# A change to a kernel

A Trainium2 kernel in Tile. Each change is traced through the code before it is run; then its result is given, and at the end why.

## The inputs

From the reference program:

~~~python
kernel_name = 'mk_conv_attn_hybrid_d2_conv_nhwc128_b553b7'
def setup_inputs(seed: int = 0):
    np.random.seed(seed)
    _w = jnp.asarray
    def _rec_inputs():
        import jax
        import jax.numpy as jnp
        _gk = jax.random.key(seed)
        x = 7.22e-05 + 1 * jax.random.normal(jax.random.fold_in(_gk, 1), (16, 64, 64, 128), jnp.float32)
        return x
    x = _rec_inputs()
    def _L0_conv_setup():
        import jax, jax.numpy as jnp
        import numpy as np
        from jax import lax
        B, H, W_DIM, C = (16, 64, 64, 128)
        KH, KW = (3, 3)
        key = jax.random.key(seed)
        k1, k2 = jax.random.split(key)
        x = jax.random.normal(k1, (B, H, W_DIM, C), dtype=jnp.float32)
        W = jax.random.normal(k2, (KH, KW, C, 2 * C), dtype=jnp.float32) * 0.05
        b = jnp.zeros((2 * C,), dtype=jnp.float32)
        return {'x': x, 'W': W, 'b': b}
    _L0_conv_all = _L0_conv_setup()
    _L0_conv_in = {k: v for k, v in _L0_conv_all.items() if k in ('W', 'b', )}
    del _L0_conv_all
    def _L1_attn_setup():
        import jax, jax.numpy as jnp
        import numpy as np
        DIM = 128
        NUM_HEADS = 8
        key = jax.random.key(seed)
        ks = jax.random.split(key, 5)
        B, L, C = (4, 16384, DIM)
        x = jax.random.normal(ks[0], (B, L, C), dtype=jnp.float32)
        w_qkv = jax.random.normal(ks[1], (C, 3 * C), dtype=jnp.float32) * C ** (-0.5)
        b_qkv = jax.random.normal(ks[2], (3 * C,), dtype=jnp.float32) * 0.02
        w_proj = jax.random.normal(ks[3], (C, C), dtype=jnp.float32) * C ** (-0.5)
        b_proj = jax.random.normal(ks[4], (C,), dtype=jnp.float32) * 0.02
        return {'x': x, 'w_qkv': w_qkv, 'b_qkv': b_qkv, 'w_proj': w_proj, 'b_proj': b_proj}
    _L1_attn_all = _L1_attn_setup()
    _L1_attn_in = {k: v for k, v in _L1_attn_all.items() if k in ('w_qkv', 'b_qkv', 'w_proj', 'b_proj', )}
    del _L1_attn_all
    def _L1_ffn_setup():
        import jax, jax.numpy as jnp
        import numpy as np
        B, S, D, E, H, O, K = (512, 2048, 128, 64, 512, 128, 8)
        key = jax.random.key(seed)
        k0, k1, k2, k3 = jax.random.split(key, 4)
        x = jax.random.normal(k0, (B, S, D), dtype=jnp.float32)
        gate_w = jax.random.normal(k1, (E, D), dtype=jnp.float32) * (1.0 / np.sqrt(D))
        gate_b = jnp.zeros((E,), dtype=jnp.float32)
        weight1 = jax.random.uniform(k2, (E, D + 1, H), dtype=jnp.float32, minval=-1.0, maxval=1.0) * (1.0 / np.sqrt(D + 1))
        weight2 = jax.random.uniform(k3, (E, H + 1, O), dtype=jnp.float32, minval=-1.0, maxval=1.0) * (1.0 / np.sqrt(H + 1))
        return {'x': x, 'gate_w': gate_w, 'gate_b': gate_b, 'weight1': weight1, 'weight2': weight2}
    _L1_ffn_all = _L1_ffn_setup()
    _L1_ffn_in = {k: v for k, v in _L1_ffn_all.items() if k in ('gate_w', 'gate_b', 'weight1', 'weight2', )}
    del _L1_ffn_all
    return {
        "x": x,
        "L0_conv_W": _L0_conv_in["W"],
        "L0_conv_b": _L0_conv_in["b"],
        "L1_attn_w_qkv": _L1_attn_in["w_qkv"],
        "L1_attn_b_qkv": _L1_attn_in["b_qkv"],
        "L1_attn_w_proj": _L1_attn_in["w_proj"],
        "L1_attn_b_proj": _L1_attn_in["b_proj"],
        "L1_ffn_gate_w": _L1_ffn_in["gate_w"],
        "L1_ffn_gate_b": _L1_ffn_in["gate_b"],
        "L1_ffn_weight1": _L1_ffn_in["weight1"],
        "L1_ffn_weight2": _L1_ffn_in["weight2"],
    }
~~~

## The kernel

This version passes the check below. Parts that the changes do not touch are left out, as marked.

~~~python
from contextlib import ExitStack
import concourse.bass as bass
import concourse.tile as tile
from concourse import mybir
from concourse.bass import ds
from concourse.masks import make_identity
from concourse._compat import with_exitstack
F32 = mybir.dt.float32
BF16 = mybir.dt.bfloat16
I32 = mybir.dt.int32
AF = mybir.ActivationFunctionType
ALU = mybir.AluOpType
AX = mybir.AxisListType
PSUM = bass.MemoryType.PSUM
DRAM = bass.MemoryType.DRAM
P = 128
B, IMG, C = 16, 64, 128
NPIX = IMG * IMG
NCH = 8
SW = IMG // NCH
CHW = NPIX // NCH
NA = CHW // P
HEADS, HD = 8, 16
E, FF = 64, 512
NH = NA * HEADS
STEPS = 32
# ... lines 27 to 32 stand in the diff
PREP_AT = [150, 154, 158, 162, 168, 182, 186, 190]
HUGE = -3.0e38
def bcast(ap, axis, n):
    shape = list(ap.shape)
    return ap.unsqueeze(axis).to_broadcast(shape[:axis] + [n] + shape[axis:])
def at_image(ap, b):
    return ap[b : b + 1] if isinstance(b, int) else ap[ds(b, 1)]
def window(k):
    return min(max(SW * k - int(REACH), 0), IMG - WIN)
@with_exitstack
def conv_attn_moe_kernel(
    ctx: ExitStack,
    tc: tile.TileContext,
    x: bass.AP,
# ... lines 47 to 57 left out
):
    nc = tc.nc
    dram = ctx.enter_context(tc.tile_pool(name="dram", bufs=1, space=DRAM))
    t2_d = dram.tile([B, NPIX, C], F32, name="t2_d")
    wt_d = dram.tile([B, E, NPIX], F32, name="wt_d")
    oe_d = dram.tile([B, E, C], F32, name="oe_d")
    const = ctx.enter_context(tc.tile_pool(name="const", bufs=1))
# ... lines 65 to 67 left out
    with ExitStack() as s:
        Images(s, tc, x, conv_w, conv_b, w_qkv, b_qkv, w_proj, b_proj, gate_w, gate_b,
               dram, t2_d, wt_d, pooled).run()
# ... lines 71 to 74 left out
class Plan:
    def __init__(self):
        self.slots = {}
    def add(self, slot, fn):
        self.slots.setdefault(slot, []).append(fn)
    def emit(self, slot):
        for fn in self.slots.get(slot, ()):
            fn()
    def emit_all(self):
        for slot in sorted(self.slots):
            self.emit(slot)
    def take(self, other, lo, hi, shift):
        for slot in sorted(other.slots):
            if lo <= slot < hi:
                for fn in other.slots[slot]:
                    self.add(slot + shift, fn)
class Images:
    def __init__(self, ctx, tc, x, conv_w, conv_b, w_qkv, b_qkv, w_proj, b_proj, gate_w, gate_b,
                 dram, t2_d, wt_d, pooled):
        self.tc, self.nc, self.x = tc, tc.nc, x
        self.t2_d, self.wt_d, self.pooled = t2_d, wt_d, pooled
# ... lines 96 to 104 stand in the diff
        self.ps_c = ctx.enter_context(tc.tile_pool(name="ps_c", bufs=1, space=PSUM))
        ps_a = ctx.enter_context(tc.tile_pool(name="ps_a", bufs=1, space=PSUM))
        self.acc = ps_a.tile([P, CHW], F32, name="acc")
        def keep(shape, name, dtype=F32):
            return cp.tile(shape, dtype, name=name)
        self.ident = ident = keep([P, P], "ident")
        make_identity(nc, ident)
        self.big = keep([P, NPIX], "big")
        self.wconv = wconv = keep([P, 9, 2, C], "wconv")
        wraw = self.big[:, : 9 * 2 * C].rearrange("p (t o) -> p t o", t=9)
        nc.sync.dma_start(wraw, conv_w.rearrange("kh kw c o -> c (kh kw) o"))
        for s in range(2):
            nc.vector.tensor_copy(wconv[:, :, s, :], wraw[:, :, s::2])
        self.cb = keep([P, 2], "cb")
        nc.sync.dma_start(self.cb, conv_b.rearrange("(c s) -> c s", s=2))
        self.wqkv = keep([P, 3 * C], "wqkv")
        nc.sync.dma_start(self.wqkv, w_qkv)
        self.bqkv = keep([P, 3, C], "bqkv")
        nc.sync.dma_start(self.bqkv, b_qkv.rearrange("(s c) -> s c", s=3).partition_broadcast(P))
        self.wproj = keep([P, C], "wproj")
        nc.sync.dma_start(self.wproj, w_proj)
        self.bproj = keep([P, C], "bproj")
        nc.sync.dma_start(self.bproj, b_proj.partition_broadcast(P))
        graw = keep([E, C], "graw")
# ... lines 129 to 132 left out
        gps = self.bank("gps")[:, 0, :E]
        nc.tensor.transpose(gps, graw, ident[:E, :E])
        nc.vector.tensor_copy(self.gate, gps)
        self.half = keep([P, NA], "half")
        nc.vector.memset(self.half, -0.5)
        self.one = keep([P, 1], "one")
        nc.vector.memset(self.one, 1.0)
        grp = keep([P, 32], "grp")
        nc.vector.tensor_reduce(grp, ident.rearrange("p (g k) -> p g k", k=4), AX.X, ALU.add)
        self.avg = keep([P, P], "avg")
        nc.vector.tensor_scalar(
            self.avg.rearrange("p (g k) -> p g k", k=4), bcast(grp, 2, 4), 0.25, None, ALU.mult
        )
# ... lines 146 to 174 stand in the diff
        nc.gpsimd.memset(pad[:, IMG + 1, :], 0.0)
        nc.gpsimd.memset(pad[:, 1 : IMG + 1, 0], 0.0)
        nc.gpsimd.memset(pad[:, 1 : IMG + 1, IMG + 1], 0.0)
        self.cd = keep([P, 2, CHW], "cd")
        self.pc = keep([P, 3, 2, CHW], "pc", BF16)
        self.farthest = keep([P, 2], "farthest")
        nc.vector.memset(self.farthest, 0.0)
        self.xl = keep([P, NA, C], "xl")
        self.gst = keep([P, NCH, nc.vector.BN_STATS_DIM], "gst")
        self.gmv = keep([P, 4], "gmv")
        self.xres = [keep([P, NA, C], f"xres{i}") for i in range(2)]
        self.t1 = [keep([P, NA, C], f"t1{i}") for i in range(2)]
        self.tr = [keep([P, CHW], f"tr{i}") for i in range(2)]
# ... lines 188 to 193 stand in the diff
        self.den = keep([P, NH, HD], "den")
        self.att = keep([P, NH, HD], "att")
        self.sc = [keep([P, 4, HD, HD], f"sc{i}") for i in range(2)]
        self.ev = keep([P, 4, HD, HD], "ev")
        self.logits = keep([E, NPIX], "logits")
        self.top8 = keep([E, 8], "top8")
        self.ntop = keep([E, 1], "ntop")
        self.ssum = keep([E, NCH], "ssum")
        self.rsum = keep([E, 1], "rsum")
        self.pool_sum = keep([P, E], "pool_sum")
    def bank(self, name):
        return self.bcp.tile([P, 2, 512], F32, name=name, tag="bc")
    def prep(self, b, turns, slot, norm_slot):
        nc, plan, st = self.nc, Plan(), {}
        xt = at_image(self.x, b).rearrange("b r w c -> (b r w) c").rearrange(
            "(t a p) c -> t p a c", a=NA, p=P)
        def load(t):
            nc.sync.dma_start(self.xl, xt[t])
        def turn(t):
            st["ps"] = self.bank("xps")
            for a in range(NA):
                nc.tensor.transpose(st["ps"][:, 0, P * a : P * (a + 1)], self.xl[:, a, :], self.ident)
        def stats(t):
            v = self.big[:, CHW * t : CHW * (t + 1)]
            nc.scalar.copy(v, st["ps"][:, 0, :])
            nc.vector.bn_stats(self.gst[:, t, :], v)
        for t, at in enumerate(turns):
            plan.add(at - 3, lambda t=t: load(t))
            plan.add(at + 0.5, lambda t=t: turn(t))
            plan.add(at + 1, lambda t=t: stats(t))
# ... lines 224 to 226 left out
        def group2():
            st["ps"] = self.bank("gps")[:, 0, :]
            nc.tensor.matmul(st["ps"][:, 0:2], self.avg, gmv[:, 0:2], start=True, stop=True)
        def group3():
            nc.vector.tensor_copy(gmv[:, 2:4], st["ps"][:, 0:2])
            nc.vector.tensor_tensor(gmv[:, 0:1], gmv[:, 0:1], gmv[:, 2:3], ALU.subtract)
            nc.vector.tensor_tensor(gmv[:, 1:2], gmv[:, 0:1], gmv[:, 0:1], ALU.mult)
        def group4():
            st["ps"] = self.bank("gps")[:, 0, :]
            nc.tensor.matmul(st["ps"][:, 0:1], self.avg, gmv[:, 1:2], start=True, stop=True)
        def group5():
            nc.vector.scalar_tensor_tensor(
                gmv[:, 3:4], st["ps"][:, 0:1], GN_EPS, gmv[:, 3:4], ALU.add, ALU.add
            )
            nc.gpsimd.tensor_tensor(gmv[:, 3:4], gmv[:, 3:4], self.half[:, 0:1], ALU.pow)
        for i, fn in enumerate((group1, group2, group3, group4, group5)):
            plan.add(slot + i + 0.5 * (i % 2), fn)
        def normalize(t):
            nc.vector.tensor_scalar(
                self.pad[:, 1 + 8 * t : 9 + 8 * t, 1 : 1 + IMG],
# ... lines 247 to 267 stand in the diff
            if t == 0:
                st["ps"] = self.ps_c.tile([P, CHW], F32, name="cps", tag="c")
            kh, kw = divmod(t, 3)
            nc.tensor.matmul(
                st["ps"], self.wconv[:, t, s, :],
                self.pad[:, kh + par : kh + par + 63 : 2, kw + 16 * col : kw + 16 * col + 16],
                start=(t == 0), stop=(t == 8),
            )
        def coords(s):
            ps, hs = st["ps"], slice(256 * s, 256 * (s + 1))
            off = ps.rearrange("p (r w t) -> p t r w", w=SW, t=2)
            cd = self.cd[:, :, hs].rearrange("p t (r w) -> p t r w", w=SW)
            cb = self.cb[:, s : s + 1]
            nc.vector.scalar_tensor_tensor(
                cd[:, 0], off[:, 0], cb, bcast(self.iot[:, 32 * s : 32 * (s + 1)], 2, SW),
                ALU.add, ALU.add,
            )
            nc.vector.scalar_tensor_tensor(
                cd[:, 1], off[:, 1], cb, bcast(self.iot[:, SW * k : SW * (k + 1)], 1, 32),
                ALU.add, ALU.add,
            )
            far = self.sm.tile([P, 1], F32, name="far")
            nc.vector.tensor_reduce(far, ps, AX.X, ALU.max, apply_absolute_value=True)
            nc.vector.tensor_tensor(
                self.farthest[:, s : s + 1], self.farthest[:, s : s + 1], far, ALU.max
# ... lines 293 to 302 stand in the diff
            nc.scalar.copy(self.pc[:, 1], self.cd)
# ... lines 304 to 314 stand in the diff
                plan.add(slot + 10 * s + t + 0.5, lambda s=s, t=t: tap(s, t))
            plan.add(slot + 10 * s + 9, lambda s=s: coords(s))
# ... lines 317 to 378 stand in the diff
        def stats():
            for a in range(NA):
                st = self.sm.tile([P, nc.vector.BN_STATS_DIM], F32, name="ln_st")
                nc.vector.bn_stats(st, src[:, a, :])
# ... lines 383 to 396 stand in the diff
            v = at_image(ap, b)
            if len(v.shape) == 4:
                v = v.rearrange("b r w c -> b (r w) c")
            return v.rearrange("b (r q h a) c -> (b q) r h (a c)", r=IMG, q=NCH, h=2)[k]
        def copy(ap, t, load):
            for h in range(2):
                at, rows = strip(ap)[:, h], t.rearrange("(r h) a c -> r h (a c)", h=2)[:, h]
                nc.sync.dma_start(*((rows, at) if load else (at, rows)))
        def add(rel, fn):
            plan.add(slot + rel, fn)
        xres, t1 = self.xres[k % 2], self.t1[k % 2]
        add(-6, lambda: copy(self.x, xres, True))
        add(0, lambda: nc.scalar.copy(self.tr[0], self.acc))
        def first():
            st["ps"] = self.bank("mps")
            for a in range(NA):
                nc.tensor.transpose(
                    st["ps"][:, 0, P * a : P * (a + 1)], self.tr[0][:, a::NA], self.ident
                )
        add(1.5, first)
# ... lines 417 to 419 left out
        self.layer_norm(t1, self.xln, plan, slot + 2)
        def turn(src, name):
            st["ps"] = self.bank(name)
            for a in range(NA):
                nc.tensor.transpose(st["ps"][:, 0, P * a : P * (a + 1)], src[:, a, :], self.ident)
        xlnT = self.tr[1].rearrange("d (a p) -> d a p", a=NA)
        add(4.5, lambda: turn(self.xln, "lps"))
        add(5, lambda: nc.scalar.copy(self.tr[1], st["ps"][:, 0, :]))
        def qkv_mm(i):
            st["q", i] = self.bank("qps")
            for a in range(2):
                nc.tensor.matmul(st["q", i][:, a, : 3 * C], xlnT[:, 2 * i + a, :], self.wqkv,
                                 start=True, stop=True)
        def qkv_add(i):
            nc.vector.tensor_tensor(
                self.qkv[:, :, 2 * i : 2 * i + 2, :].rearrange("p s a c -> p a s c"),
                st["q", i][:, :, : 3 * C].rearrange("p a (s c) -> p a s c", s=3),
                bcast(self.bqkv, 1, 2), ALU.add,
# ... lines 438 to 445 left out
        def ends():
            nc.scalar.mul(qa, qa, C ** -0.5)
            nc.vector.tensor_reduce(self.kmm[:, 0, :], ka, AX.X, ALU.max)
            nc.vector.tensor_reduce(self.kmm[:, 1, :], ka, AX.X, ALU.min)
        def scores():
            nc.gpsimd.tensor_tensor(top, qa, bcast(self.kmm[:, 0, :], 2, HD), ALU.mult)
            nc.gpsimd.tensor_tensor(den, qa, bcast(self.kmm[:, 1, :], 2, HD), ALU.mult)
# ... lines 453 to 455 left out
        add(12, lambda: nc.gpsimd.tensor_tensor(t1, t1, bcast(self.bproj, 1, NA), ALU.add))
        def score(i):
            hs, sc = slice(4 * i, 4 * (i + 1)), self.sc[i % 2]
            nc.gpsimd.tensor_tensor(sc, bcast(qa[:, hs], 3, HD), bcast(ka[:, hs], 2, HD), ALU.mult)
            nc.gpsimd.tensor_tensor(sc, sc, bcast(top[:, hs], 3, HD), ALU.subtract)
        def weigh(i):
            hs = slice(4 * i, 4 * (i + 1))
            nc.gpsimd.tensor_tensor(self.ev, self.sc[i % 2], bcast(va[:, hs], 2, HD), ALU.mult)
        ng = NH // 4
        begin = [13 + (21 * i) // 8 for i in range(ng + 1)]
        for i in range(ng + 1):
# ... lines 467 to 477 left out
            if i % 4 == 3:
                hs = slice(4 * (i - 3), 4 * (i + 1))
                add(begin[i] + 4, lambda hs=hs: nc.vector.reciprocal(den[:, hs], den[:, hs]))
        rel = begin[ng] + 3
        add(rel, lambda: nc.vector.tensor_tensor(att, att, den, ALU.mult))
        atf = att.rearrange("p (a h) d -> p a (h d)", a=NA)
        attT = self.tr[0].rearrange("d (a p) -> d a p", a=NA)
        add(rel + 2.5, lambda: turn(atf, "ops"))
        add(rel + 3, lambda: nc.scalar.copy(self.tr[0], st["ps"][:, 0, :]))
        def proj():
            st["ps"] = self.bank("pps")
            for a in range(NA):
                nc.tensor.matmul(st["ps"][:, 0, P * a : P * (a + 1)], attT[:, a, :], self.wproj,
                                 start=True, stop=True)
        def second():
            v = t1.rearrange("p a c -> p (a c)")
            nc.vector.tensor_tensor(v, st["ps"][:, 0, :], v, ALU.add)
            copy(self.t2_d, t1, False)
        add(rel + 4.5, proj)
        add(rel + 5, second)
        self.layer_norm(t1, self.xln, plan, slot + rel + 6)
# ... lines 499 to 502 left out
        xinT = self.tr[1].rearrange("d (p a) -> d p a", a=NA)
        add(rel + 9, lambda: nc.scalar.copy(
            xinT, st["ps"][:, 0, :].rearrange("d (a p) -> d p a", a=NA)))
        def gate():
            st["ps"] = self.bank("gps")
            nc.tensor.matmul(st["ps"][:E, 0, :], self.gate, self.tr[1], start=True, stop=True)
        add(rel + 10.5, gate)
        add(rel + 11, lambda: nc.scalar.activation(
            self.logits[:, CHW * k : CHW * (k + 1)], st["ps"][:E, 0, :], AF.Identity,
            bias=self.gb))
        return plan
    def tail(self, b, slot, turns):
        nc, plan, st = self.nc, Plan(), {}
        logits, mark = self.logits, self.big[:E]
        def best():
            nc.vector.max(self.top8, logits)
            nc.vector.tensor_scalar(self.ntop, self.top8[:, 0:1], -1.0, None, ALU.mult)
        def expo(k):
            ks = slice(CHW * k, CHW * (k + 1))
            nc.scalar.activation(
                logits[:, ks], logits[:, ks], AF.Exp, bias=self.ntop,
                accum_out=self.ssum[:, k : k + 1],
            )
        def choose(k):
            ks = slice(CHW * k, CHW * (k + 1))
            nc.vector.scalar_tensor_tensor(
                mark[:, ks], mark[:, ks], HUGE, logits[:, ks], ALU.is_le, ALU.mult
# ... lines 530 to 533 left out
        def scale(k):
            ks = slice(CHW * k, CHW * (k + 1))
            nc.vector.tensor_scalar(mark[:, ks], mark[:, ks], self.rsum, None, ALU.mult)
        plan.add(slot, best)
        plan.add(slot + 2, lambda: nc.vector.match_replace(mark, self.top8, logits, HUGE))
        for k in range(NCH):
            plan.add(slot + 4 + k, lambda k=k: expo(k))
            plan.add(slot + 5 + k, lambda k=k: choose(k))
            plan.add(slot + 14 + k, lambda k=k: scale(k))
        plan.add(slot + 13, total)
        plan.add(slot + 22, lambda: nc.sync.dma_start(
            at_image(self.wt_d, b).rearrange("b e n -> (b e) n"), mark))
        def load(k):
            nc.sync.dma_start(
                self.xl.rearrange("p a c -> p (a c)"),
                at_image(self.xin_d, b).rearrange("b n p f -> (b n) p f")[k])
        def turn(k):
            st["ps"] = self.bank("wps")
            for a in range(NA):
                nc.tensor.transpose(
                    st["ps"][:, 0, E * a : E * (a + 1)],
                    mark[:, CHW * k + a : CHW * (k + 1) : NA], self.ident[:E, :E],
                )
        def copy(k):
            st["wt"] = self.sm.tile([P, NA * E], F32, name="wtT", bufs=1)
            nc.scalar.copy(st["wt"], st["ps"][:, 0, : NA * E])
        def add(k):
            st["ps"] = self.bank("pacc")
            for a in range(NA):
                nc.tensor.matmul(
                    st["ps"][:, 0, :E], self.xl[:, a, :], st["wt"][:, E * a : E * (a + 1)],
                    start=(a == 0), stop=(a == NA - 1),
                )
        def keep(k):
            if k == 0:
                nc.vector.tensor_copy(self.pool_sum, st["ps"][:, 0, :E])
            else:
                nc.vector.tensor_tensor(self.pool_sum, st["ps"][:, 0, :E], self.pool_sum, ALU.add)
            if k == NCH - 1:
                nc.vector.tensor_copy(
                    self.pooled[:, :, b : b + 1] if isinstance(b, int)
                    else self.pooled[:, :, ds(b, 1)], self.pool_sum.unsqueeze(2))
        for k in range(NCH):
            for at, fn in ((-2, load), (0.5, turn), (1, copy), (2.5, add), (3, keep)):
                plan.add(turns[k] + at, lambda fn=fn, k=k: fn(k))
        return plan
    def image(self, b, before, following):
        plan = Plan()
        if before:
            for k in (6, 7):
                plan.take(self.tokens(b - 1, k, STEPS * (k + 1) + 5), SLOTS, 2 * SLOTS, -SLOTS)
            plan.take(self.tail(b - 1, 54, TAIL_AT), 0, SLOTS, 0)
# ... lines 586 to 599 stand in the diff
        with tc.manual_schedule():
            self.prep(0, range(3, 67, 8), 80, 90).emit_all()
            for t in range(8):
                self.load_rows(t)
            self.conv(0, 0).emit_all()
            self.image(0, False, True)
        with tc.For_i(1, B - 1, 1) as b:
            with tc.manual_schedule():
                self.image(b, True, True)
        with tc.manual_schedule():
            self.image(B - 1, True, False)
            last = Plan()
            for k in (6, 7):
                last.take(self.tokens(B - 1, k, STEPS * (k + 1) + 5), SLOTS, 2 * SLOTS, -SLOTS)
            last.take(self.tail(B - 1, 54, TAIL_AT), 0, SLOTS, 0)
            last.emit_all()
        self.general()
    def general(self):
        tc, nc = self.tc, self.nc
        far, cb = self.farthest, self.cb
        bias = self.sm.tile([P, 2], F32, name="bias")
        nc.vector.tensor_reduce(
            bias, cb.unsqueeze(2), AX.X, ALU.max, apply_absolute_value=True)
        nc.vector.tensor_tensor(far, far, bias, ALU.add)
        worst = self.sm.tile([P, 1], F32, name="worst")
        nc.vector.tensor_reduce(worst, far, AX.X, ALU.max)
        ps = self.bank("fps")[0:1, 0, :P]
        nc.tensor.transpose(ps, worst, self.ident)
        most = self.sm.tile([1, 1], F32, name="most")
        nc.vector.tensor_reduce(most, ps, AX.X, ALU.max)
        nc.vector.tensor_scalar(most, most, REACH, None, ALU.is_gt)
        flag = self.sm.tile([1, 1], I32, name="flag")
        nc.vector.tensor_copy(flag, most)
        over = nc.values_load(flag[0:1, 0:1], min_val=0, max_val=1)
        with tc.If(over > 0):
            red2 = self.ev.rearrange("p a b c -> p (a b c)")
            with tc.For_i(0, B, 1) as b:
                with tc.manual_schedule():
                    self.prep(b, range(3, 67, 8), 80, 90).emit_all()
                    for t in range(8):
                        self.load_rows(t)
# ... lines 641 to 684 stand in the diff
    hp = ctx.enter_context(tc.tile_pool(name="exph", bufs=2))
    pp = ctx.enter_context(tc.tile_pool(name="expp", bufs=2, space=PSUM))
    nf = FF // P
    for e0 in range(0, E, EG):
        es = slice(e0, e0 + EG)
        w1 = wp.tile([P, EG, FF], F32, name="w1")
        nc.sync.dma_start(w1, weight1[es, 0:C, :].rearrange("e d f -> d e f"))
        b1 = wp.tile([1, EG, FF], F32, name="b1")
        nc.sync.dma_start(b1, weight1[es, C : C + 1, :].rearrange("e d f -> d e f"))
        w2 = wp.tile([P, EG, nf, C], F32, name="w2")
        for e in range(EG):
            nc.scalar.dma_start(
                w2[:, e], weight2[e0 + e, 0:FF, :].rearrange("(n f) o -> f n o", f=P)
            )
        b2 = wp.tile([1, EG, C], F32, name="b2")
        nc.scalar.dma_start(b2, weight2[es, FF : FF + 1, :].rearrange("e f o -> f e o"))
        hps = pp.tile([P, EG, nf, B], F32, name="hps")
        for e in range(EG):
            for n in range(nf):
                fs = slice(P * n, P * (n + 1))
# ... lines 705 to 708 left out
        h = hp.tile([P, EG, nf, B], F32, name="h")
        nc.scalar.activation(h, hps, AF.Gelu)
        yps = pp.tile([B, EG, C], F32, name="yps")
        for e in range(EG):
            for n in range(nf):
                nc.tensor.matmul(yps[:, e, :], h[:, e, n, :], w2[:, e, n, :],
                                 start=(n == 0), stop=False)
            nc.tensor.matmul(yps[:, e, :], ones[0:1, :], b2[:, e, :], start=False, stop=True)
        y = hp.tile([B, EG, C], F32, name="y")
        nc.vector.tensor_copy(y, yps)
        nc.sync.dma_start(oe_d[:, es, :], y)
def combine(ctx, tc, t2_d, wt_d, oe_d, out):
    nc = tc.nc
    lp = ctx.enter_context(tc.tile_pool(name="cmb", bufs=3))
    pp = ctx.enter_context(tc.tile_pool(name="cmbp", bufs=4, space=PSUM))
    def strips(image):
        return image.rearrange("(r q h a) c -> r h q (a c)", r=IMG, q=NCH, h=2)
    for b in range(B):
        wt = lp.tile([E, NPIX], F32, name="wt")
        nc.scalar.dma_start(wt, wt_d[b])
        oe = lp.tile([E, C], F32, name="oe")
        nc.scalar.dma_start(oe, oe_d[b])
        t2 = lp.tile([P, NCH, NA, C], F32, name="t2c")
        rows = t2.rearrange("(r h) q a c -> r h q (a c)", h=2)
        for h in range(2):
            nc.sync.dma_start(rows[:, h], strips(t2_d[b])[:, h])
        for k in range(NCH):
            ops = pp.tile([P, NA, C], F32, name="cops")
            for a in range(NA):
                nc.tensor.matmul(ops[:, a, :], wt[:, CHW * k + a : CHW * (k + 1) : NA], oe,
                                 start=True, stop=True)
            nc.vector.tensor_tensor(t2[:, k], t2[:, k], ops, ALU.add)
        for h in range(2):
            nc.sync.dma_start(strips(out[b].rearrange("r w c -> (r w) c"))[:, h], rows[:, h])
_INS = ['x', 'L0_conv_W', 'L0_conv_b', 'L1_attn_w_qkv', 'L1_attn_b_qkv', 'L1_attn_w_proj',
        'L1_attn_b_proj', 'L1_ffn_gate_w', 'L1_ffn_gate_b', 'L1_ffn_weight1', 'L1_ffn_weight2']
_OUTS = [((B, IMG, IMG, C), 'float32')]
def kernel(**inputs):
# ... lines 747 to 753 left out
    for name in _INS:
        a = _np.ascontiguousarray(inputs[name])
        arrays[f"in_{name}_dram"] = a
        args.append(nc.dram_tensor(f"in_{name}_dram", a.shape, _mybir.dt.from_np(a.dtype), kind="ExternalInput").ap())
    for i, (shape, dtype) in enumerate(_OUTS):
        dt = _mybir.dt.from_np(_np.dtype(dtype))
        args.append(nc.dram_tensor(f"out_{i}_dram", shape, dt, kind="ExternalOutput").ap())
# ... lines 761 to 765 left out
~~~

## The check

Each version is built for the chip and then run in the instruction-level simulator with its race detector on. The run must end, and the outputs must be finite and agree with the reference within bounds. A version can fail by a data race, a semaphore race, a deadlock, NaN or inf, wrong values, a read of memory that it has not written, or a refusal by the build. The simulator fills memory that was never written with NaN and refuses most reads of bytes that still belong to an earlier tile. Tile gives a tile its slot at its first write; tiles of one tag take their slots in the order in which the code first writes them, while other ready work may be reordered; a deadlock over slots is found when the kernel is built.

## Change 1, to the kernel above

~~~diff
--- before.py
+++ after.py
@@ -27,6 +27,8 @@
 SLOTS = NCH * STEPS
 WIN = 32
 REACH = 12.0
+NSEG = (IMG // 2 + int(REACH)) * SW
+SEG0 = CHW - NSEG
 GN_EPS, LN_EPS = 1e-5, 1e-5
 EG = 4
 TAIL_AT = [86, 91, 96, 101, 115, 120, 125, 131]
@@ -96,9 +98,10 @@
         nc = tc.nc
         self.xn_d = dram.tile([C, IMG, IMG], F32, name="xn_d")
         self.xin_d = dram.tile([B, NCH, P, NA * C], F32, name="xin_d")
+        self.pc_d = dram.tile([C, 3, 2, CHW], BF16, name="pc_d")
         self.cp = cp = ctx.enter_context(tc.tile_pool(name="imgc", bufs=1))
-        self.hat = ctx.enter_context(tc.tile_pool(name="hat", bufs=3))
-        self.prp = ctx.enter_context(tc.tile_pool(name="prp", bufs=5))
+        self.hat = ctx.enter_context(tc.tile_pool(name="hat", bufs=1))
+        self.prp = ctx.enter_context(tc.tile_pool(name="prp", bufs=6))
         self.sm = ctx.enter_context(tc.tile_pool(name="sm", bufs=2))
         self.bcp = ctx.enter_context(tc.tile_pool(name="bcp", bufs=2, space=PSUM))
         self.ps_y = ctx.enter_context(tc.tile_pool(name="ps_y", bufs=2, space=PSUM))
@@ -146,29 +149,46 @@
         self.iot = keep([P, IMG], "iot")
         nc.gpsimd.iota(self.iot, [[1, IMG]], base=0, channel_multiplier=0,
                        allow_small_or_imprecise_dtypes=True)
-        self.sel = keep([97, 32, IMG], "sel", BF16)
-        self.selw = keep([97, 32, WIN], "selw", BF16)
-        for t in range(3):
-            ps = slice(32 * t, 32 * (t + 1))
-            nc.vector.tensor_copy(self.sel[ps], bcast(ident[ps, ps], 2, IMG))
-            for a in range(2):
-                chs = slice(32 * t + 16 * a, 32 * t + 16 * (a + 1))
-                nc.vector.tensor_copy(
-                    self.selw[ps].rearrange("p (t a h) n -> p t a h n", a=2, h=2)[:, :, a],
-                    bcast(ident[ps, chs].rearrange("p (t h) -> p t h", h=2), 3, WIN),
+        sgn = keep([P, IMG], "sgn", BF16)
+        nc.vector.memset(sgn[:, : IMG // 2], -1.0)
+        nc.vector.memset(sgn[:, IMG // 2 :], 1.0)
+        srow = keep([1, IMG], "srow")
+        nc.vector.tensor_scalar(
+            srow[:, : IMG // 2], self.iot[0:1, : IMG // 2], 1.0, None, ALU.add)
+        nc.vector.tensor_scalar(
+            srow[:, IMG // 2 :], self.iot[0:1, IMG // 2 :], -1.0, 1.0, ALU.mult, ALU.add)
+        srow16 = keep([1, IMG], "srow16", BF16)
+        nc.vector.tensor_copy(srow16, srow)
+        id16 = keep([16, 16], "id16", BF16)
+        nc.vector.tensor_copy(id16, ident[:16, :16])
+        ones16 = keep([1, 16], "ones16", BF16)
+        nc.vector.memset(ones16, 1.0)
+        pat = keep([P, 16], "pat", BF16)
+        nc.vector.memset(pat, 0.0)
+        for a in range(2):
+            for t in range(3):
+                nc.sync.dma_start(pat[64 * a + 16 * t : 64 * a + 16 * (t + 1)], id16)
+            nc.sync.dma_start(pat[64 * a + 48 : 64 * a + 49], ones16)
+            nc.sync.dma_start(sgn[64 * a + 48 : 64 * a + 49], srow16)
+        self.pat, self.sgn = pat, sgn
+        self.sel = keep([P, 8, 2, 2, 32], "sel", BF16)
+        for s in range(2):
+            for h in range(2):
+                nc.vector.tensor_tensor(
+                    self.sel[:, :, s, h], bcast(pat[:, h::2], 2, 32),
+                    bcast(sgn[:, 32 * s : 32 * (s + 1)], 1, 8), ALU.mult,
                 )
-        for sel, n in ((self.sel, IMG), (self.selw, WIN)):
-            nc.vector.tensor_scalar(
-                sel[96:97], bcast(self.iot[96:97, :n], 1, 32), -1.0, None, ALU.mult
-            )
-        self.parts = [keep([97, 4, 2, CHW], f"parts{i}", BF16) for i in range(2)]
+        self.selw = [keep([P, 8, 2 * WIN], f"selw{i}", BF16) for i in range(2)]
+        self.parts = [keep([P, 4, 2, CHW], f"parts{i}", BF16) for i in range(2)]
         for t in self.parts:
-            nc.vector.memset(t[96:97], 1.0)
-        self.red = keep([P, 8, 32], "red")
-        nc.vector.memset(self.red, 0.0)
-        rflat = self.red.rearrange("p t m -> p (t m)")
-        for u in range(4):
-            nc.vector.memset(rflat[32 * u : 32 * (u + 1), 16 * (u // 2) + u % 2 :: 34], -1.0)
+            nc.vector.memset(t, 1.0)
+        self.red = [keep([P, 8, 32], f"red{o}") for o in range(2)]
+        for o in range(2):
+            nc.vector.memset(self.red[o], 0.0)
+            rflat = self.red[o].rearrange("p t m -> p (t m)")
+            for u in range(4):
+                nc.vector.memset(
+                    rflat[32 * u : 32 * (u + 1), 16 * (u // 2 ^ o) + u % 2 :: 34], 1.0)
         self.xr = [keep([P, 8, IMG], f"xr{t}") for t in range(8)]
         self.pad = pad = keep([P, IMG + 2, IMG + 2], "pad")
         nc.gpsimd.memset(pad[:, 0, :], 0.0)
@@ -188,6 +208,7 @@
         self.xln = keep([P, NA, C], "xln")
         self.mv = keep([P, NA, 2], "mv")
         self.rstd = keep([P, NA], "rstd")
+        self.shift = keep([P, NA], "shift")
         self.qkv = keep([P, 3, NA, C], "qkv")
         self.kmm = keep([P, 2, NH], "kmm")
         self.top = keep([P, NH, HD], "top")
@@ -247,21 +268,46 @@
                 self.big[:, CHW * t : CHW * (t + 1)].rearrange("p (i j) -> p i j", j=IMG),
                 gmv[:, 2:3], gmv[:, 3:4], ALU.subtract, ALU.mult,
             )
-        def store(t):
-            rs = slice(32 * t, 32 * (t + 1))
-            nc.sync.dma_start(
-                self.xn_d[:, rs, :], self.pad[:, 1 + 32 * t : 33 + 32 * t, 1 : 1 + IMG]
-            )
+        pin = self.pad[:, 1 : 1 + IMG, 1 : 1 + IMG]
+        big = self.big.rearrange("p (i j) -> p i j", j=IMG)
+        mid = IMG // 2
+        def along(s):
+            if s == 0:
+                nc.vector.tensor_tensor(
+                    big[:, :, : mid - 1], pin[:, :, : mid - 1], pin[:, :, 1:mid], ALU.subtract)
+                nc.scalar.copy(big[:, :, mid - 1 : mid + 1], pin[:, :, mid - 1 : mid + 1])
+            else:
+                nc.vector.tensor_tensor(
+                    big[:, :, mid + 1 :], pin[:, :, mid + 1 :], pin[:, :, mid : IMG - 1],
+                    ALU.subtract)
+        def down(r):
+            st = self.xl.rearrange("p a c -> p (a c)").rearrange("p (i j) -> p i j", j=IMG)
+            lo, hi = 8 * r, 8 * (r + 1)
+            if r == 3:
+                nc.vector.tensor_tensor(
+                    st[:, :7], big[:, lo : hi - 1], big[:, lo + 1 : hi], ALU.subtract)
+                nc.scalar.copy(st[:, 7], big[:, hi - 1])
+            elif r == 4:
+                nc.vector.tensor_tensor(
+                    st[:, 1:], big[:, lo + 1 : hi], big[:, lo : hi - 1], ALU.subtract)
+                nc.scalar.copy(st[:, 0], big[:, lo])
+            else:
+                d = 1 if r < 4 else -1
+                nc.vector.tensor_tensor(
+                    st, big[:, lo:hi], big[:, lo + d : hi + d], ALU.subtract)
+            nc.sync.dma_start(self.xn_d[:, lo:hi, :], st)
         for t in range(NCH):
-            plan.add(norm_slot + t, lambda t=t: normalize(t))
-        for t in range(2):
-            plan.add(norm_slot + 4 + 4 * t, lambda t=t: store(t))
+            plan.add(norm_slot + t // 2, lambda t=t: normalize(t))
+            plan.add(norm_slot + 6 + 2 * t, lambda t=t: down(t))
+        for s in range(2):
+            plan.add(norm_slot + 4 + s, lambda s=s: along(s))
         return plan
     def load_rows(self, t):
-        src = self.xn_d.rearrange("(m t h) i j -> t h i m j", t=8, h=2)
-        for h in range(2):
-            self.nc.sync.dma_start(self.xr[t][64 * h : 64 * (h + 1)], src[t, h])
-    def conv(self, k, slot, first=0):
+        src = self.xn_d.rearrange("(m t h) (s i) j -> t s h i m j", t=8, h=2, s=2)
+        for q in range(4):
+            self.nc.sync.dma_start(
+                self.xr[t][32 * q : 32 * (q + 1)], src[t, q // 2, q % 2])
+    def conv(self, k, slot):
         nc, plan, st = self.nc, Plan(), {}
         par, col = divmod(k, 4)
         def tap(s, t):
@@ -293,10 +339,11 @@
             )
         def clip():
             nc.vector.tensor_scalar(self.cd, self.cd, 0.0, float(IMG - 1), ALU.max, ALU.min)
-            if first:
-                nc.vector.tensor_scalar(
-                    self.cd[:, 1], self.cd[:, 1], float(first), None, ALU.subtract
-                )
+            nc.gpsimd.tensor_tensor(
+                self.selw[k % 2].rearrange("p t (h j) -> p (t h) j", h=2),
+                bcast(self.pat, 2, WIN),
+                bcast(self.sgn[:, window(k) : window(k) + WIN], 1, 16), ALU.mult,
+            )
             nc.scalar.copy(self.pc[:, 0], self.cd)
         def part2():
             nc.vector.tensor_tensor(self.cd, self.cd, self.pc[:, 0], ALU.subtract)
@@ -304,11 +351,14 @@
         def part3():
             nc.vector.tensor_tensor(self.pc[:, 2], self.cd, self.pc[:, 1], ALU.subtract)
         def spread():
-            to = self.parts[k % 2]
-            for m in range(4):
+            nc.sync.dma_start(self.pc_d, self.pc)
+            src = self.pc_d.rearrange("(m a c) p s n -> a p c m (s n)", m=4, a=2)
+            for a in range(2):
                 for t in range(3):
+                    at = 64 * a + 16 * t
                     nc.sync.dma_start(
-                        to[32 * t : 32 * (t + 1), m], self.pc[32 * m : 32 * (m + 1), t]
+                        self.parts[k % 2][at : at + 16].rearrange("c m s n -> c m (s n)"),
+                        src[a, t],
                     )
         for s in range(2):
             for t in range(9):
@@ -317,62 +367,88 @@
         for i, fn in enumerate((clip, part2, part3, spread)):
             plan.add(slot + 20 + i, fn)
         return plan
+    def ramps(self, out, src):
+        self.nc.scalar.activation(out, src, AF.Relu, bias=self.one, scale=-1.0)
+        return self.nc.scalar.activation(out, out, AF.Relu, bias=self.one, scale=-1.0)
     def sample(self, plan, after):
         nc = self.nc
-        rows, cols, prods = {}, {}, {}
-        for i in range(SLOTS + 3):
+        rows, cols, prods, ys = {}, {}, {}, {}
+        behind = {}
+        def half(j, s):
+            k, sj = divmod(j, STEPS)
+            t, m = divmod(sj, 4)
+            w0, o = window(k), m % 2
+            for u in range(4):
+                a, h = u // 2, u % 2
+                g, v = 32 * (2 * s + h), 32 * (2 * (a ^ o) + h)
+                for lo, hi in ((0, NSEG),) if s == 0 else ((SEG0, NSEG), (NSEG, CHW)):
+                    mm = nc.tensor.matmul(
+                        ys[j][v : v + 32, lo:hi], self.xr[t][g : g + 32, 2 * m + a, w0 : w0 + WIN],
+                        rows[j][g : g + 32, a, lo - SEG0 * s : hi - SEG0 * s],
+                        start=(s == 0), stop=(hi == CHW),
+                    )
+                    if s == 1:
+                        self.tc.add_manual_dep(
+                            mm.ins, behind[j],
+                            mybir.DependencyInfo(
+                                mybir.DependencyClass.Sync, mybir.DependencyReason.DATA),
+                            reason="one row group at a time in a bank",
+                        )
+        for i in range(SLOTS + 4):
             k, s = divmod(i, STEPS)
-            parts = self.parts[k % 2]
+            parts, selw = self.parts[k % 2], self.selw[k % 2]
             plan.emit(i)
+            j = i - 3
+            if j + 1 < SLOTS and j + 1 >= 0:
+                ys[j + 1] = self.ps_y.tile([P, CHW], F32, name="yps", tag="y")
+                half(j + 1, 0)
+            if 0 <= j < SLOTS:
+                half(j, 1)
+                rows.pop(j)
+                prods[j] = self.prp.tile([P, CHW], F32, name="prod")
+                prod = nc.vector.scalar_tensor_tensor(
+                    prods[j], cols[j - j % 2][:, j % 2, :], 1.0, ys.pop(j), ALU.min, ALU.mult
+                )
+                behind[j + 1] = prod.ins.name
             if i < SLOTS:
                 t, m = divmod(s, 4)
                 ps = self.bank("rps")
                 for a in range(2):
-                    nc.tensor.matmul(
-                        ps[:, a, :], self.sel[:, 16 * a + 2 * t : 16 * a + 2 * t + 2, :],
-                        parts[:, m, 0, :], start=True, stop=True,
-                    )
-                rows[i] = self.hat.tile([P, 2, CHW], F32, name="rhat")
-                nc.scalar.activation(rows[i], ps, AF.Abs)
+                    for sg in range(2):
+                        nc.tensor.matmul(
+                            ps[64 * sg : 64 * (sg + 1), a, :NSEG],
+                            self.sel[64 * a : 64 * (a + 1), t, sg].rearrange("p h i -> p (h i)"),
+                            parts[64 * a : 64 * (a + 1), m, 0, SEG0 * sg : SEG0 * sg + NSEG],
+                            start=True, stop=True,
+                        )
+                rows[i] = self.hat.tile([P, 2, NSEG], F32, name="rhat", bufs=4)
                 if s % 2 == 0:
-                    ps = self.bank("jps")
-                    for a in range(2):
-                        nc.tensor.matmul(
-                            ps[:, a, :], self.selw[:, 4 * t : 4 * t + 4, :],
-                            parts[:, m + a, 1, :], start=True, stop=True,
-                        )
-                    cols[i] = self.hat.tile([P, 2, CHW], F32, name="chat", bufs=2)
-                    nc.scalar.activation(cols[i], ps, AF.Abs)
+                    pc = self.bank("jps")
+                    for e in range(2):
+                        for a in range(2):
+                            v = 64 * (a ^ e)
+                            nc.tensor.matmul(
+                                pc[v : v + 64, e, :], selw[64 * a : 64 * (a + 1), t],
+                                parts[64 * a : 64 * (a + 1), m + e, 1, :], start=True, stop=True,
+                            )
+                    cols[i] = self.hat.tile([P, 2, CHW], F32, name="chat", bufs=3)
+                if s % 4 == 3:
+                    nc.vector.tensor_scalar(
+                        rows[i], ps[:, :, :NSEG], 0.0, 1.0, ALU.max, ALU.min)
                 else:
-                    nc.scalar.activation(
-                        cols[i - 1], cols[i - 1], AF.Relu, bias=self.one, scale=-1.0
-                    )
-            plan.emit(i + 0.5)
-            j = i - 2
-            if 0 <= j < SLOTS:
-                kj, sj = divmod(j, STEPS)
-                t, m = divmod(sj, 4)
-                w0 = window(kj)
-                hat = rows.pop(j)
-                yps = self.ps_y.tile([P, CHW], F32, name="yps", tag="y")
-                for u in range(4):
-                    a, hp = u // 2, slice(64 * (u % 2), 64 * (u % 2) + 64)
-                    nc.tensor.matmul(
-                        yps[32 * u : 32 * (u + 1), :],
-                        self.xr[t][hp, 2 * m + a, w0 : w0 + WIN], hat[hp, a, :],
-                        start=True, stop=True,
-                    )
-                prods[j] = self.prp.tile([P, CHW], F32, name="prod")
-                nc.vector.tensor_tensor(prods[j], yps, cols[j - j % 2][:, j % 2, :], ALU.mult)
-            if i < SLOTS:
-                nc.vector.tensor_scalar(rows[i], rows[i], 1.0, 0.0, ALU.subtract, ALU.min)
+                    ramp = self.ramps(rows[i], ps[:, :, :NSEG])
+                    if i == 2:
+                        behind[0] = ramp.ins.name
+                if s % 2 == 0:
+                    nc.scalar.activation(cols[i], pc, AF.Relu)
             if 0 <= j < SLOTS and j % 4 == 3:
                 t = (j % STEPS) // 4
                 for m in range(4):
                     nc.tensor.matmul(
-                        self.acc[32 * m : 32 * (m + 1), :], self.red[:, t, :],
+                        self.acc[32 * m : 32 * (m + 1), :], self.red[m % 2][:, t, :],
                         prods.pop(j - 3 + m), start=(t == 0), stop=(t == 7),
                     )
+            plan.emit(i + 0.5)
             after(i)
     def layer_norm(self, src, dst, plan, slot):
         nc, mv, rstd = self.nc, self.mv, self.rstd
@@ -383,14 +459,16 @@
                 nc.vector.bn_aggr(mv[:, a, :], st)
             nc.vector.tensor_scalar(rstd, mv[:, :, 1], LN_EPS, None, ALU.add)
             nc.gpsimd.tensor_tensor(rstd, rstd, self.half, ALU.pow)
-        def scale():
+        def shift():
+            nc.vector.scalar_tensor_tensor(
+                self.shift, mv[:, :, 0], -1.0, rstd, ALU.mult, ALU.mult)
             for a in range(NA):
-                nc.vector.tensor_scalar(
-                    dst[:, a, :], src[:, a, :], mv[:, a, 0:1], rstd[:, a : a + 1],
-                    ALU.subtract, ALU.mult,
+                nc.scalar.activation(
+                    dst[:, a, :], src[:, a, :], AF.Identity, bias=self.shift[:, a : a + 1],
+                    scale=rstd[:, a : a + 1],
                 )
         plan.add(slot, stats)
-        plan.add(slot + 1, scale)
+        plan.add(slot + 1, shift)
     def tokens(self, b, k, slot):
         nc, plan, st = self.nc, Plan(), {}
         def strip(ap):
@@ -586,14 +664,14 @@
         for k in range(NCH):
             plan.take(self.tokens(b, k, STEPS * (k + 1) + 5), 0, SLOTS, 0)
             if k + 1 < NCH:
-                plan.take(self.conv(k + 1, STEPS * k + 4, window(k + 1)), 0, SLOTS, 0)
+                plan.take(self.conv(k + 1, STEPS * k + 4), 0, SLOTS, 0)
         if following:
             plan.take(self.prep(b + 1, PREP_AT, 193, 216), 0, SLOTS, 0)
             plan.take(self.conv(0, STEPS * (NCH - 1) + 4), 0, SLOTS, 0)
+        at = {max(242 + 2 * t, SLOTS - STEPS + 4 * t + 7): t for t in range(8)}
         def after(i):
-            t, late = divmod(i - STEPS * (NCH - 1) - 5, 4)
-            if following and late == 0 and 0 <= t < 8:
-                self.load_rows(t)
+            if following and i in at:
+                self.load_rows(at[i])
         self.sample(plan, after)
     def run(self):
         tc = self.tc
@@ -641,44 +719,45 @@
                     for k in range(NCH):
                         self.conv(k, 0).emit_all()
                         nc.vector.memset(red2[:, :512], 0.0)
-                        for h in range(2):
+                        for q in range(4):
                             for a in range(2):
                                 nc.vector.memset(
-                                    red2[64 * h : 64 * (h + 1), 48 * a + h : 512 : 66], -1.0)
+                                    red2[32 * q : 32 * (q + 1), 48 * a + q % 2 : 512 : 66], 1.0)
                         self.sample_all(k, red2)
                         self.tokens(b, k, 0).emit_all()
                     self.tail(b, 0, range(30, 70, 5)).emit_all()
     def sample_all(self, k, red2):
         nc, parts = self.nc, self.parts[k % 2]
-        for s in range(STEPS):
-            t, m = divmod(s, 4)
+        for i in range(STEPS):
+            t, m = divmod(i, 4)
             hats = []
             for c in range(2):
                 ps = self.bank("rps")
                 for a in range(2):
                     nc.tensor.matmul(
-                        ps[:, a, :], self.sel[:, 16 * a + 2 * t : 16 * a + 2 * t + 2, :],
-                        parts[:, m, c, :], start=True, stop=True,
+                        ps[:, a, :],
+                        self.sel[64 * a : 64 * (a + 1), t].rearrange("p s h i -> p (s h i)"),
+                        parts[64 * a : 64 * (a + 1), m, c, :], start=True, stop=True,
                     )
-                hats.append(self.hat.tile([P, 2, CHW], F32, name="rhat"))
-                nc.scalar.activation(hats[c], ps, AF.Abs)
-            nc.vector.tensor_scalar(hats[0], hats[0], 1.0, 0.0, ALU.subtract, ALU.min)
-            nc.scalar.activation(hats[1], hats[1], AF.Relu, bias=self.one, scale=-1.0)
+                hats.append(self.hat.tile([P, 2, CHW], F32, name="chat", bufs=3))
+                nc.vector.tensor_scalar(hats[c], ps, 0.0, 1.0, ALU.max, ALU.min)
             for a in range(2):
-                yps = self.ps_y.tile([P, CHW], F32, name="yps", tag="y")
-                for h in range(2):
-                    hp = slice(64 * h, 64 * (h + 1))
+                for s in range(2):
+                    yps = self.ps_y.tile([P, CHW], F32, name="yps", tag="y")
+                    for q in range(4):
+                        g = 32 * (2 * s + q % 2)
+                        nc.tensor.matmul(
+                            yps[32 * q : 32 * (q + 1), :],
+                            self.xr[t][g : g + 32, 2 * m + a, 32 * (q // 2) : 32 * (q // 2) + 32],
+                            hats[0][g : g + 32, a, :], start=True, stop=True,
+                        )
+                    prod = self.prp.tile([P, CHW], F32, name="prod")
+                    nc.vector.tensor_tensor(prod, hats[1][:, a, :], yps, ALU.mult)
+                    u = 2 * t + a
                     nc.tensor.matmul(
-                        yps[hp, :], self.xr[t][hp, 2 * m + a, :], hats[0][hp, a, :],
-                        start=True, stop=True,
+                        self.acc[32 * m : 32 * (m + 1), :], red2[:, 32 * u : 32 * (u + 1)], prod,
+                        start=(u == 0 and s == 0), stop=(u == 15 and s == 1),
                     )
-                prod = self.prp.tile([P, CHW], F32, name="prod")
-                nc.vector.tensor_tensor(prod, yps, hats[1][:, a, :], ALU.mult)
-                u = 2 * t + a
-                nc.tensor.matmul(
-                    self.acc[32 * m : 32 * (m + 1), :], red2[:, 32 * u : 32 * (u + 1)], prod,
-                    start=(u == 0), stop=(u == 15),
-                )
 def experts(ctx, tc, weight1, weight2, pooled, ones, oe_d):
     nc = tc.nc
     wp = ctx.enter_context(tc.tile_pool(name="expw", bufs=3))
~~~

### Trace

1. The hunks in order.
- Constants: `NSEG` = (32+12)·8 = 352, `SEG0` = 512−352 = 160.
- Pools: new DRAM tile `pc_d`; `hat` bufs 3→1 with bufs per tag; `prp` 5→6.
- Constants in SBUF: `sgn`, `srow`, `srow16`, `id16`, `ones16`, `pat`; `sel` [128,8,2,2,32]; two `selw`; `parts` on 128 partitions; two `red`.
- New `shift` [128,4].
- `prep`: `store` is replaced by `along` and `down` (differences in `big`, staged through `xl`); `load_rows` makes four 32-partition DMAs; `conv` loses `first`.
- `clip` builds `selw[k % 2]` on GpSimd.
- `spread` goes through `pc_d`.
- `sample`: lag 3, `half` matmuls into `yps` with `add_manual_dep`, row- and column-tiled matmuls into `rps` and `jps`, `ramps`.
- `layer_norm` normalizes on ScalarE.
- `image`: new slots for `load_rows`.
- `general`, `sample_all`: new `red2` pattern and 32-row matmuls into `yps`.

2. Constants. `pat` rows 64a..64a+47 hold three copies of `id16`, row 64a+48 ones, rows 49..63 zero. `sgn` row 48 holds j+1 for j<32 and 1−j above. `parts` is memset to 1.0 everywhere, so row 48 carries the constant and rows 49..63 meet zero weights. A matmul over 64 rows gives (i+1)−y for i<32 and y+1−i above, the three bf16 pieces summed. Every byte has a writer before `sel` reads it. Both inputs of the `sel` and `selw` products start at partition 0 in SBUF, and GpSimd touches no PSUM.

3. Does the arithmetic hold? For a position y≤31, Σ(x_i−x_{i+1})·clamp(i+1−y) over i<31 plus x_31·clamp(32−y) telescopes to linear interpolation. Index 32 has clamp(y−31)=0. For y in (31,32) the two copied entries give x_31(32−y)+x_32(y−31). `along` and `down` copy exactly indices 31 and 32 (`st[:, 7]` at r=3, `st[:, 0]` at r=4). `down` at r=7 reads rows 55..62, at r=0 rows 1..8, all in range. `ramps` gives relu(1−relu(1−v)) = clamp(v,0,1). For columns, Relu then `ALU.min` with 1.0 does the same.

4. Do segments and windows cover the nonzero ramps? Chunk position is r·8+w. Rows below 32 are nonzero only for y<32, hence r<44 with offsets within 12: columns 0..351. Rows from 32 need y>31, hence r≥20: columns 160..511. Windows are 0,0,4,12,20,28,32,32. For k=2 (w 16..23, x in 4..35) the nonzero ramps are j≥4 up to 35, inside 4..35. For k=6, x≥36 and j≤63 lie inside 32..63; lower ramps are zero. The coverage is exact.

5. Index agreement. `xr[t]` partition 32(2s+h)+i holds channel 16m'+2t+h; `rows` has partition 64·sg+32h+i, and `half` uses `g = 32 * (2 * s + h)` on both. `spread` puts channel 32m+16a+c at row 64a+16t+c, matching `2 * m + a` and `pat[:, h::2]`. `yps` group 2(a^o)+h matches `pc[64*(a^e)]` with e = m%2, as even steps have even m. `red[o]`: `u // 2 ^ o` parses as (u//2)^o = a; start 16a+h with step 34 gives t·32+16a+2t+h, at most 255. Output channels land correctly.

6. Slots in `prep`, for norm_slot 216. `normalize` 216..219, `along` 220, 221, `down` 222..236. `conv(0)` taps begin at 228.5, after the last `normalize`. `load_rows` stands at 242, 244, 246, 248, 250, 251, 255, 259. The last reader of `xr[7]` is j=255 at i=258, and the loop reaches i=259. `xr[5]` is last read at j=247, i=250, before 251. `xl` is free after the turn at 190.5. `selw[1]` for chunk 1 is written at slot 24, after the last reader of the earlier chunk 7.

7. Pool slots. `rhat`: `rows[i-3]` has its last reader emitted before `rows[i]` is written, so 4 suffice. `chat`: `cols[i]` is read until i+4, before `cols[i+4]` is written, within 3 slots. `yps`: two live tiles, 2 bufs. `prod`: four live before the reduction, 6 bufs. No slot cycle appears. In SBUF the growth (`parts` unchanged per partition, `red` +1 KiB, `prod` +2 KiB, `chat` +4 KiB) is offset by `sel` 4→2 KiB and `rhat` 12→11 KiB.

8. Accumulation in `half`. The four s=0 matmuls use `start=True` on four different quadrants and clear those bits. At s=1, columns 160..351 add and 352..511 overwrite on clear bits. This follows the Trainium skill, "PSUM — Partial Sum Buffer": a first matmul clears the bank on its own quadrants only, and later ones overwrite where the bit is clear. All 512 columns are written before the product reads them.

9. Row tiles in `half`. Quadrant 0 is written from rows 0..31 at s=0 and from rows 64..95 at s=1. The same skill page states that two TensorE writes from different row tiles of one tiling mode into one bank and quadrant collide unless software synchronizes them. `half(j, 1)` waits on `behind[j]`, the product of j−1. That product reads `ys[j-1]`, so it waits for `half(j-1, 1)`, emitted after `half(j, 0)`. The Trainium skill, "TensorE: Matmul & The Clock Gate", states that matmuls end in program order, so `half(j, 0)` is complete. For j=0, `behind[0]` is the ramp at i=2, which depends on the `rps` matmuls emitted after `half(0, 0)`. The same-quadrant pair is closed. Within one `half`, row tiles g=0 and g=32 write the same bank at different quadrants with no wait; the measured collision needs the same quadrant, though the vendor wording quoted there forbids the shared bank. This remains a risk.

10. `rps` and `jps`. In `rps`, row tile a writes bank a, so they never meet. In `jps` the order is (rows 0, partitions 0..63, bank 0), (rows 64, 64..127, bank 0), (rows 0, 64..127, bank 1), (rows 64, 0..63, bank 1): shared banks, disjoint quadrants, each written once.

11. `sample_all`. Each `yps` quadrant gets one matmul; the `acc` group runs from (u=0,s=0) to (u=15,s=1). `red2` start 48a+h, step 66, gives 32(2t+a)+16a+2t+h, at most 511. With weights 0.05 and 1152 terms the offsets have deviation about 1.7, so 12 is seven deviations away and the branch is very probably skipped.

12. `layer_norm` and `spread`. `shift` is written on VectorE before the Identity reads it; (x−mean)·rstd = x·rstd+shift, with [128,1] pointer operands. `pc_d` is a pool tile written whole, then read by six DMAs with 16 partitions on dim 0, under tracked dependencies. The lines defining `gmv` are left out.

13. Weighing. Values, coverage, slots and first writes all close. The riskiest new access is the s=1 matmul of `half` into a quadrant written by another row tile, closed by the `add_manual_dep` on `behind[j]`. The remaining exposure is the shared bank on disjoint quadrants in `half` and `jps`, which would show as a data race if judged per bank. The forecast is a pass.

Verdict before the run: it passes the check (chance of passing: 66 in 100).

### Result

The version passed the check. It also gave the right result on a Trainium2 chip.

## Why change 1 passed

A near version failed with a data race:

~~~text
PsumBankConflict: PSUM bank conflict (core 0): PE WRITE(yps_426) and the earlier PE WRITE(yps_426) both use PSUM bank 4, partitions 0-31, and nothing orders them: the earlier instruction is PE instruction #78 and engine PE is only synchronized with PE instructions through #77. PSUM collision: two Tensor Engine matmuls from different row tiles (stationary operands at SBUF partitions 0 and 64, tiling mode 32x32) write the same PSUM bank quadrant (partitions 0-31 and 0-31) without ordering. The PE array runs different row tiles of one tiling mode concurrently; on trn2 this is NRT error 1004 (PSUM_COLLISION) at 4 or more fp32 columns per matmul and silently wrong sums at 1-2 columns.
[cut]
~~~

From that version to this one:

~~~diff
--- before.py
+++ after.py
@@ -370,8 +370,9 @@
     def ramps(self, out, src):
         self.nc.scalar.activation(out, src, AF.Relu, bias=self.one, scale=-1.0)
-        self.nc.scalar.activation(out, out, AF.Relu, bias=self.one, scale=-1.0)
+        return self.nc.scalar.activation(out, out, AF.Relu, bias=self.one, scale=-1.0)
     def sample(self, plan, after):
         nc = self.nc
         rows, cols, prods, ys = {}, {}, {}, {}
+        behind = {}
         def half(j, s):
             k, sj = divmod(j, STEPS)
@@ -381,9 +382,17 @@
                 a, h = u // 2, u % 2
                 g, v = 32 * (2 * s + h), 32 * (2 * (a ^ o) + h)
-                nc.tensor.matmul(
-                    ys[j][v : v + 32, SEG0 * s : SEG0 * s + NSEG],
-                    self.xr[t][g : g + 32, 2 * m + a, w0 : w0 + WIN], rows[j][g : g + 32, a, :],
-                    start=(s == 0), stop=(s == 1),
-                )
+                for lo, hi in ((0, NSEG),) if s == 0 else ((SEG0, NSEG), (NSEG, CHW)):
+                    mm = nc.tensor.matmul(
+                        ys[j][v : v + 32, lo:hi], self.xr[t][g : g + 32, 2 * m + a, w0 : w0 + WIN],
+                        rows[j][g : g + 32, a, lo - SEG0 * s : hi - SEG0 * s],
+                        start=(s == 0), stop=(hi == CHW),
+                    )
+                    if s == 1:
+                        self.tc.add_manual_dep(
+                            mm.ins, behind[j],
+                            mybir.DependencyInfo(
+                                mybir.DependencyClass.Sync, mybir.DependencyReason.DATA),
+                            reason="one row group at a time in a bank",
+                        )
         for i in range(SLOTS + 4):
             k, s = divmod(i, STEPS)
@@ -398,7 +407,8 @@
                 rows.pop(j)
                 prods[j] = self.prp.tile([P, CHW], F32, name="prod")
-                nc.vector.scalar_tensor_tensor(
+                prod = nc.vector.scalar_tensor_tensor(
                     prods[j], cols[j - j % 2][:, j % 2, :], 1.0, ys.pop(j), ALU.min, ALU.mult
                 )
+                behind[j + 1] = prod.ins.name
             if i < SLOTS:
                 t, m = divmod(s, 4)
@@ -427,5 +437,7 @@
                         rows[i], ps[:, :, :NSEG], 0.0, 1.0, ALU.max, ALU.min)
                 else:
-                    self.ramps(rows[i], ps[:, :, :NSEG])
+                    ramp = self.ramps(rows[i], ps[:, :, :NSEG])
+                    if i == 2:
+                        behind[0] = ramp.ins.name
                 if s % 2 == 0:
                     nc.scalar.activation(cols[i], pc, AF.Relu)
~~~

The weak place is `half`. Quadrant 0 of a `yps` tile is written at `s == 0` from stationary partitions 0..31 and at `s == 1` from 64..95 (`g` = `32 * (2 * s + h)`). The Trainium skill, "PSUM — Partial Sum Buffer", and the message both state the rule: two row tiles of one tiling mode writing one bank and quadrant collide unless ordered.

The near version had no wait. Its message names `yps_426`, bank 4, partitions 0-31, operands at partitions 0 and 64, likely the `u` = 0 matmuls of `half(j, 0)` and `half(j, 1)`.

Here every `s == 1` matmul gets `add_manual_dep(mm.ins, behind[j], ...)` of class `Sync`. `behind[j]` is the product of step j−1, which reads the result of `half(j-1, 1)`, emitted after `half(j, 0)`. The Trainium skill, "TensorE: Matmul & The Clock Gate", states that matmuls end in program order. For j = 0, `behind[0]` is the ramp at `i == 2`, which depends on `rps` matmuls emitted after `half(0, 0)`.

The vendor wording quoted on the PSUM page forbids the whole bank; the message and that page's measurement name the quadrant. Row tiles still share a bank on disjoint quadrants in `half` and `jps`; the chip run was right with that. The split at `NSEG` without the wait: not run.

The trace in hindsight. The forecast was right. Step 9 decided it, by the real cause: the wait on `behind[j]`.

Step 6 is false in "250, 251, 255" and "before 251": for t = 5, max(252, 251) = 252. The order after i = 250 still holds. Step 7 is false in "is offset by": the listed growth is 1+2+4 = 7 KiB against 2+1 = 3 KiB saved; no total was formed, and the build settles the space.

The doubt of steps 9 and 13, a shared bank on disjoint quadrants, is settled for the checker and for this chip run. Step 11 rested on an estimate that the `general` branch is skipped; no run shows `sample_all` executing. Step 12 named the left-out `gmv` lines.

To carry over. When a change splits one PSUM accumulation over matmuls whose stationary operands start at different partition groups, list bank and quadrant for each write, and find for every pair of different row tiles of one tiling mode in the same bank and quadrant a real wait on the first write or on an instruction that follows it and shows it complete, or an explicit TensorE drain, the first loop trip included.
